# Feed-forward tile loop: completion signalling of the hidden-layer ReLU halves, and placement of the half-residual update on the Vector engine

A Trainium2 kernel in raw Bass, reviewed for correctness before it was run.

## The reference

~~~python
import numpy as np
import jax
import jax.numpy as jnp
def _softmax(x, axis=-1):
    return jax.nn.softmax(x, axis=axis)
def _gelu(x):
    return jax.nn.gelu(x, approximate=True)
def _silu(x):
    return jax.nn.silu(x)
def _sigmoid(x):
    return jax.nn.sigmoid(x)
def _layernorm(x, axis=-1, eps=1e-05):
    m = jnp.mean(x, axis=axis, keepdims=True)
    v = jnp.var(x, axis=axis, keepdims=True)
    return (x - m) / jnp.sqrt(v + eps)
def _scatter_add(tgt, idx, src, axis=0):
    return tgt.at[idx].add(src)
def _segment_sum(src, seg, n):
    return jax.ops.segment_sum(src, seg, n)
kernel_name = 'mk_macaron_d1_jaxref_r8_fa618f'
def setup_inputs(seed: int=0):
    np.random.seed(seed)
    _w = jnp.asarray
    def _L0_attn_setup():
        import jax, jax.numpy as jnp
        import numpy as np
        EMBED_DIM = 128
        NUM_HEADS = 16
        HEAD_DIM = EMBED_DIM // NUM_HEADS
        KERNEL_SIZE = 64
        B, L = (2, 256)
        key = jax.random.key(seed)
        ks = jax.random.split(key, 6)
        x = jax.random.normal(ks[0], (B, L, EMBED_DIM), dtype=jnp.float32)
        qkv_w = jax.random.normal(ks[1], (EMBED_DIM, 3 * EMBED_DIM), dtype=jnp.float32) / np.sqrt(EMBED_DIM)
        qkv_b = jnp.zeros((3 * EMBED_DIM,), dtype=jnp.float32)
        out_w = jax.random.normal(ks[2], (EMBED_DIM, EMBED_DIM), dtype=jnp.float32) / np.sqrt(EMBED_DIM)
        out_b = jnp.zeros((EMBED_DIM,), dtype=jnp.float32)
        proj = jax.random.normal(ks[3], (NUM_HEADS, HEAD_DIM, KERNEL_SIZE), dtype=jnp.float32) / np.sqrt(HEAD_DIM)
        return {'x': x, 'qkv_w': qkv_w, 'qkv_b': qkv_b, 'out_w': out_w, 'out_b': out_b, 'proj': proj}
    _L0_attn_in = _L0_attn_setup()
    def _L0_ffn_setup():
        import jax, jax.numpy as jnp
        import numpy as np
        B, S, D, F, E = (8, 128, 128, 512, 8)
        EPS = 1e-05
        key = jax.random.key(seed)
        ks = jax.random.split(key, 4)
        s = 0.02
        return {'input_features': jax.random.normal(ks[0], (B, S, D), jnp.float32), 'centroids': jax.random.normal(ks[1], (E, D), jnp.float32) * 0.1, 'ln_g': jnp.ones((E, D), jnp.float32), 'ln_b': jnp.zeros((E, D), jnp.float32), 'w1': jax.random.normal(ks[2], (E, D, F), jnp.float32) * s, 'b1': jnp.zeros((E, F), jnp.float32), 'w2': jax.random.normal(ks[3], (E, F, D), jnp.float32) * s, 'b2': jnp.zeros((E, D), jnp.float32)}
    _L0_ffn_in = _L0_ffn_setup()
    _d = {'L0_attn_x': _L0_attn_in['x'], 'L0_attn_qkv_w': _L0_attn_in['qkv_w'], 'L0_attn_qkv_b': _L0_attn_in['qkv_b'], 'L0_attn_out_w': _L0_attn_in['out_w'], 'L0_attn_out_b': _L0_attn_in['out_b'], 'L0_attn_proj': _L0_attn_in['proj'], 'L0_ffn_centroids': _L0_ffn_in['centroids'], 'L0_ffn_ln_g': _L0_ffn_in['ln_g'], 'L0_ffn_ln_b': _L0_ffn_in['ln_b'], 'L0_ffn_w1': _L0_ffn_in['w1'], 'L0_ffn_b1': _L0_ffn_in['b1'], 'L0_ffn_w2': _L0_ffn_in['w2'], 'L0_ffn_b2': _L0_ffn_in['b2']}
    _x0 = _d['L0_attn_x']
    _d['L0_attn_x'] = jax.random.normal(jax.random.fold_in(jax.random.key(seed), 1), (2, 1024, 128), dtype=_x0.dtype)
    del _x0
    return _d
def reference(L0_attn_x, L0_attn_qkv_w, L0_attn_qkv_b, L0_attn_out_w, L0_attn_out_b, L0_attn_proj, L0_ffn_centroids, L0_ffn_ln_g, L0_ffn_ln_b, L0_ffn_w1, L0_ffn_b1, L0_ffn_w2, L0_ffn_b2):
    def _L0_attn_ref(x, qkv_w, qkv_b, out_w, out_b, proj):
        import jax, jax.numpy as jnp
        import numpy as np
        EMBED_DIM = 128
        NUM_HEADS = 16
        HEAD_DIM = EMBED_DIM // NUM_HEADS
        KERNEL_SIZE = 64
        B, L = (2, 256)
        Bn, Ln, E = x.shape
        H, D, M = proj.shape
        qkv = x @ qkv_w + qkv_b
        q, k, v = jnp.split(qkv, 3, axis=-1)
        q = q.reshape(Bn, Ln, H, D).transpose(0, 2, 1, 3)
        k = k.reshape(Bn, Ln, H, D).transpose(0, 2, 1, 3)
        v = v.reshape(Bn, Ln, H, D).transpose(0, 2, 1, 3)
        q_prime = jax.nn.relu(jnp.einsum('bhld,hdm->bhlm', q, proj))
        k_prime = jax.nn.relu(jnp.einsum('bhld,hdm->bhlm', k, proj))
        kv_prod = jnp.einsum('bhlm,bhld->bhlmd', k_prime, v)
        kv_cumsum = jnp.cumsum(kv_prod, axis=2)
        context = jnp.einsum('bhlm,bhlmd->bhld', q_prime, kv_cumsum)
        k_cumsum = jnp.cumsum(k_prime, axis=2)
        norm = jnp.einsum('bhlm,bhlm->bhl', q_prime, k_cumsum)
        out = context / (norm[..., None] + 1e-06)
        out = out.transpose(0, 2, 1, 3).reshape(Bn, Ln, E)
        return out @ out_w + out_b
    def _L0_ffn_ref(input_features, centroids, ln_g, ln_b, w1, b1, w2, b2):
        import jax, jax.numpy as jnp
        import numpy as np
        B, S, D, F, E = (8, 128, 128, 512, 8)
        EPS = 1e-05
        x = input_features.reshape(-1, D)
        aff = jax.lax.stop_gradient(x @ centroids.T)
        eid = jnp.argmax(aff, axis=-1)
        alpha = jax.nn.sigmoid(jnp.sum(x * centroids[eid], axis=-1, keepdims=True))
        mu = jnp.mean(x, axis=-1, keepdims=True)
        var = jnp.mean((x - mu) ** 2, axis=-1, keepdims=True)
        xn = (x - mu) * jax.lax.rsqrt(var + EPS)
        xln = xn * ln_g[eid] + ln_b[eid]
        onehot = jax.nn.one_hot(eid, E, dtype=x.dtype)
        ffn = jnp.zeros_like(x)
        for e in range(E):
            h = jax.nn.relu(xln @ w1[e] + b1[e])
            ffn = ffn + onehot[:, e:e + 1] * (h @ w2[e] + b2[e])
        out = x + alpha * ffn
        return out.reshape(input_features.shape)
    x = L0_attn_x
    x = x + 0.5 * _L0_ffn_ref(_layernorm(x, axis=-1), L0_ffn_centroids, L0_ffn_ln_g, L0_ffn_ln_b, L0_ffn_w1, L0_ffn_b1, L0_ffn_w2, L0_ffn_b2)
    x = x + _L0_attn_ref(_layernorm(x, axis=-1), L0_attn_qkv_w, L0_attn_qkv_b, L0_attn_out_w, L0_attn_out_b, L0_attn_proj)
    x = x + 0.5 * _L0_ffn_ref(_layernorm(x, axis=-1), L0_ffn_centroids, L0_ffn_ln_g, L0_ffn_ln_b, L0_ffn_w1, L0_ffn_b1, L0_ffn_w2, L0_ffn_b2)
    return x
_drawn_inputs = setup_inputs
def setup_inputs(seed=0):
    import zlib
    import numpy as np
    out = dict(_drawn_inputs(seed))
    spreads = {'L0_attn_qkv_b': (0.0, 0.1),
     'L0_attn_out_b': (0.0, 0.1),
     'L0_ffn_ln_g': (1.0, 0.6),
     'L0_ffn_ln_b': (0.0, 2.0),
     'L0_ffn_b1': (0.0, 0.558),
     'L0_ffn_b2': (0.0, 0.1)}
    factors = {}
    for name, (base, spread) in spreads.items():
        noise = np.random.default_rng([zlib.crc32(name.encode()), seed]).standard_normal(out[name].shape)
        drawn = base * np.exp(spread * noise) if base else spread * noise
        out[name] = jnp.asarray(drawn.astype(out[name].dtype))
    for name, factor in factors.items():
        out[name] = (out[name] * factor).astype(out[name].dtype)
    return out
~~~

## The kernel before

This version passed the check below.

Parts that the change does not touch are left out, as marked.

~~~python
from contextlib import ExitStack
import concourse.bass as bass
from concourse import mybir
P = 128
F32 = mybir.dt.float32
I32 = mybir.dt.int32
F32R = mybir.dt.float32r
BF16 = mybir.dt.bfloat16
ALU = mybir.AluOpType
ACT = mybir.ActivationFunctionType
AX_X = mybir.AxisListType.X
LN_EPS = 1e-5
DEN_EPS = 1e-6
class FfnSignals:
    def __init__(self, sem, n):
        self.stats1 = sem(f"stats1_{n}")
        self.aggr1 = sem(f"aggr1_{n}")
        self.dev1 = sem(f"dev1_{n}")
        self.rstd1 = sem(f"rstd1_{n}")
        self.norm1 = sem(f"norm1_{n}")
        self.var2 = sem(f"var2_{n}")
        self.dev2 = sem(f"dev2_{n}")
        self.rstd2 = sem(f"rstd2_{n}")
        self.norm2 = sem(f"norm2_{n}")
        self.xn_stored = sem(f"xn_stored_{n}")
        self.f_turned = sem(f"f_turned_{n}")
        self.f_turned_sb = sem(f"f_turned_sb_{n}")
        self.affinity = sem(f"affinity_{n}")
        self.gate = sem(f"gate_{n}")
        self.route = sem(f"route_{n}")
        self.onehot = sem(f"onehot_{n}")
        self.counts = sem(f"counts_{n}")
        self.table = sem(f"table_{n}")
        self.place_hot = sem(f"place_hot_{n}")
        self.inverse = sem(f"inverse_{n}")
        self.sources = sem(f"sources_{n}")
        self.targets = sem(f"targets_{n}")
        self.weights = sem(f"weights_{n}")
        self.rows_turned = sem(f"rows_turned_{n}")
        self.inputs = sem(f"inputs_{n}")
        self.up = sem(f"up_{n}")
        self.relu_act = sem(f"relu_act_{n}")
        self.relu_dve = sem(f"relu_dve_{n}")
        self.down = sem(f"down_{n}")
        self.rows_out = sem(f"rows_out_{n}")
        self.halved = sem(f"halved_{n}")
        self.result = sem(f"result_{n}")
        self.rows_loaded = [sem(f"rows_loaded{r}_{n}") for r in range(4)]
        self.rows_stored = [sem(f"rows_stored{r}_{n}") for r in range(4)]
        self.mix_loaded = [sem(f"mix_loaded{q}_{n}") for q in range(4)]
def macaron_block(nc, x_in, qkv_w, qkv_b, out_w, out_b, proj, centroids, ln_g, ln_b, w1, b1, w2, b2, out):
    B, L, D = x_in.shape
    H, HD, M = proj.shape
    E, _, F = w1.shape
    NT = B * L // P
    FC = F // P
    NS = (B * L + E * (P - 1)) // P
    NB = 4
    PAIRS = H // 2
    CHUNKS = L // P
    GROUPS = CHUNKS // NB
    assert D == P and F == 4 * P and H * HD == P and 2 * M == P and B * L % P == 0 and GROUPS == 2 and PAIRS == 8
    assert NS % 4 == 3
    assert NT // NB == 4
    AGGR = 6
    W1, W2, B2, B1, GG, BB = 0, F, F + FC * P, F + FC * P + D, F + FC * P + D + FC, F + FC * P + D + FC + 1
    REC = BB + 1
    R_B1, R_G, R_B, R_C, R_QB, NR = 0, E * FC, E * FC + E, E * FC + 2 * E, E * FC + 3 * E, E * FC + 3 * E + 2
    xn_rows = nc.dram_tensor("xn_rows", [NT * P, D], F32, kind="Internal").ap()
    ffn_rows = nc.dram_tensor("ffn_rows", [(NT + NS) * P, D], F32, kind="Internal").ap()
    ctx = ExitStack()
    with ctx:
        def sb(name, shape, dt=F32):
            return ctx.enter_context(nc.sbuf_tensor(name, shape, dt))
        def sem(name):
            return ctx.enter_context(nc.semaphore(name))
        psum = ctx.enter_context(nc.psum_tensor("psum", [P, 8, 512], F32))
# ... lines 78 to 148 left out
        rows_in = sb("rows_in", [P, 4, D])
        rec = sb("rec", [P, 4, REC])
        lnT = sb("lnT", [P, 2, P])
        hid = sb("hid", [P, 2, FC, P])
        rows_out = sb("rows_out", [P, 4, D])
        xa = sb("xa", [P, NB, D])
        loop_space = rec[:, :, :].rearrange("p k r -> p (k r)")
        xaT = loop_space[:, 0:NB * P].rearrange("p (k t) -> p k t", t=P)
        v_raw = loop_space[:, NB * P:2 * NB * P].rearrange("p (k d) -> p k d", d=D)
# ... lines 158 to 222 left out
        block = ctx.enter_context(nc.Block())
        def ring(o):
            return (1 + o) % 4
        def ring_value(i, o):
# ... lines 227 to 229 left out
        LOOP_FROM, LOOP_TO = 5, NS - 2
        WIDE_G = 2 + 2 * PAIRS + 2 * NB
        WIDE_B = GROUPS * WIDE_G - 2
        KEY_ROWS = 1 + 2 * PAIRS
        def wide(b, g, idx):
            return b * WIDE_B + (1 + WIDE_G * g + idx)
        FEATURE_BANKS = 6
# ... lines 237 to 240 left out
        def turn_idx(g):
            return WIDE_G - 1 if g < GROUPS - 1 else WIDE_G - 3
        @block.sync
        def _(sp):
# ... lines 245 to 262 left out
            for n in range(2):
# ... lines 264 to 268 left out
                for o in range(-2, 2):
                    sp.wait_ge(s.rows_stored[ring(o)], ring_value(LOOP_TO, o))
                for q in range(NT // NB):
                    sp.dma_start(mix[:, q * NB:(q + 1) * NB, :],
# ... lines 273 to 281 left out
        def _(pool):
# ... lines 283 to 322 left out
            pool.wait_ge(cols_ready, 1)
            nc.gpsimd.tensor_copy(records[:, :, B1:B1 + FC],
                                  cols[:, R_B1:R_B1 + E * FC].rearrange("p (e c) -> p e c", c=FC)
                                  ).then_inc(records_ready, 1)
# ... lines 327 to 330 left out
            for n in range(2):
                s = ffn[n]
                if n == 1:
                    with pool.Fori(0, B) as b:
                        for g in range(GROUPS):
                            pool.wait_ge(wide_read, b * WIDE_B + (2 + WIDE_G * g))
                            src = v_raw[:, :, :].rearrange("p k (r a d) -> p k r a d", a=2, d=HD)
                            bias = v_bias[:, :].rearrange("p (r a d) -> p r a d", a=2, d=HD)
                            for k in range(NB):
                                nc.gpsimd.tensor_tensor(
                                    v_pair[:, g, k, :, 0:18].rearrange("p r (a d) -> p r a d", a=2)[:, :, :, 0:HD],
                                    src[:, k], bias, ALU.add).then_inc(v_ready, 1)
                                flat = v_head[:, g, k, :, :, :].rearrange("p r a w -> p r (a w)")
                                for a in range(2):
                                    nc.gpsimd.tensor_tensor(flat[:, :, 41 * a:41 * a + HD], src[:, k, :, a, :],
                                                            bias[:, :, a, :], ALU.add).then_inc(v_ready, 1)
                pool.wait_ge(s.xn_stored, 16 * (NT // NB))
                pool.wait_ge(s.sources, 1)
                AHEAD = 4
# ... lines 350 to 366 left out
        def _(act):
# ... lines 368 to 374 left out
            def deviation(out_ap, var_ap, signal):
                nc.scalar.activation(out_ap, var_ap, ACT.Sqrt, bias=eps_col[:, 0:1]).then_inc(signal, 1)
            def blocks(q):
                return slice(q * NB, (q + 1) * NB)
            act.wait_ge(filled, 6)
            nc.scalar.activation(warm[:, :], eps_col[:, :], ACT.Sqrt)
            for n in range(2):
                s = ffn[n]
                for step in range(NT // NB + 1):
                    if n == 0 and step < NT // NB:
                        act.wait_ge(s.aggr1, AGGR * (step + 1))
                        deviation(dev[:, blocks(step)], mv1[:, 1, blocks(step)], s.dev1)
                    q = step - 1
                    if q >= 0:
                        act.wait_ge(s.f_turned, q + 1)
                        nc.scalar.activation(f_turned[:, blocks(q), :], psum[:, q % 2, :], ACT.Copy
                                             ).then_inc(s.f_turned_sb, 1)
                    if n == 1 and step == NT // NB - 1:
                        act.wait_ge(s.aggr1, AGGR * (NT // NB + 1))
                        deviation(dev_f[:, :], mv_f[:, 1, :], s.dev1)
                act.wait_ge(s.var2, 2 if n == 0 else 2 * (NT // NB + 1))
                deviation(dev_b[:, :], var_b[:, NB:NB + NT], s.dev2)
                act.wait_ge(s.rstd2, 1)
                for t in range(NT):
                    nc.scalar.activation(xn[:, t, :], f[:, t, :], ACT.Copy, scale=rstd_b[:, t:t + 1]
                                         ).then_inc(s.norm2, 1)
                act.wait_ge(s.route, 1)
                nc.scalar.activation(alpha[:, :], best[:, :], ACT.Sigmoid).then_inc(s.gate, 1)
                def relu(i, o, par):
                    act.wait_ge(s.up, 2 * (i + o) + 1)
                    for c in range(FC // 2):
                        nc.scalar.activation(hid[:, par, c, :], psum[:, 4 + 2 * par, c * P:(c + 1) * P], ACT.Relu,
                                             bias=rec[:, ring(o), B1 + c:B1 + c + 1]).then_inc(s.relu_act, 1)
                def fetch(i, o):
                    at = act.value_load(owner[0:1, bass.ds(i + o, 1)], min_val=0, max_val=(E - 1) * REC)
                    if not early(i, o, 4):
                        act.wait_ge(s.rows_out, i + (o - 3))
                    flat = records[:, :, :].rearrange("p e r -> p (e r)")
                    nc.scalar.activation(rec[:, ring(o), :], flat[:, bass.ds(at, REC)], ACT.Copy
                                         ).then_inc(s.weights, 1)
                if n == 0:
                    act.wait_ge(experts_loaded, 16 * (2 + FC))
                    act.wait_ge(records_ready, 3)
                act.wait_ge(s.table, 1)
                for o in range(-1, 1):
                    fetch(1, o)
                for o in range(-1, 4):
                    fetch(1, o + 2)
                    relu(1, o, (1 + o) % 2)
                with act.Fori(LOOP_FROM, LOOP_TO - 3, 4) as i:
                    for o in range(4):
                        fetch(i, o + 2)
                        relu(i, o, (1 + o) % 2)
                for o in range(2):
                    relu(LOOP_TO, o, (1 + o) % 2)
                if n == 1:
                    continue
                act.wait_ge(s.rows_out, NS)
                act.wait_ge(w_turned_psum, 1)
                nc.scalar.activation(w_turned[:, :, :], psum[:, 4, 0:2 * P], ACT.Copy).then_inc(w_turned_sb, 1)
                for j in range(4):
                    act.wait_ge(w_feat_psum, j + 1)
# ... lines 437 to 457 left out
                with act.Fori(0, B) as b:
                    for g in range(GROUPS):
                        act.wait_ge(wide_done, wide(b, g, 0) + 1)
                        nc.scalar.activation(v_raw[:, :, :], psum[:, 1, :], ACT.Copy).then_inc(wide_read, 1)
                        for r in range(PAIRS):
                            for a, dst in ((0, qT), (1, kT)):
                                idx = 1 + 2 * r + a
                                act.wait_ge(wide_done, wide(b, g, idx) + 1)
                                nc.scalar.activation(dst[:, r, :], psum[:, wide_bank(idx), :], ACT.Relu,
                                                     bias=b_feat[:, r, a:a + 1]).then_inc(wide_read, 1)
                                if g == 1 and idx == 6:
                                    heads_turn(b, NB * g - 1)
# ... lines 470 to 490 left out
        def _(pe):
            def turn(bank, at, src):
                return nc.tensor.transpose(psum[:, bank, at:at + src.shape[0]], src, ident[0:src.shape[0], 0:src.shape[0]])
            pe.wait_ge(consts, 1)
            pe.wait_ge(small_loaded, 80)
            nc.tensor.transpose(psum[:, 3, 0:NR], rows[:, :], ident[0:NR, 0:NR]).then_inc(cols_psum, 1)
            for n in range(2):
                s = ffn[n]
                def turn_f(q):
                    pe.wait_ge(s.norm1, NB * (q + 1 + n))
                    if q >= 2:
                        pe.wait_ge(s.f_turned_sb, q - 1)
# ... lines 503 to 514 left out
                for q in range(1, NT // NB):
                    if n == 0 or q == 3:
                        affinity(q - 1)
                        turn_f(q)
                    else:
                        turn_f(q)
                        affinity(q - 1)
                last = affinity(NT // NB - 1)
                last.then_inc(s.affinity, 1)
                if n == 0:
                    pe.wait_ge(consts, 11)
                pe.wait_ge(s.onehot, 1)
                hot = onehot[:, :, :].rearrange("p e t -> p (e t)")
                nc.tensor.matmul(psum[:, 3, 0:E * NT], later[:, :], hot, start=True, stop=True)
                nc.tensor.matmul(psum[:, 3, E * NT:2 * E * NT], ones[:, :], hot, start=True, stop=True
                                 ).then_inc(s.counts, 1)
                for q in range(NT // NB):
                    pe.wait_ge(s.place_hot, q + 1)
                    for t in range(q * NB, (q + 1) * NB):
                        last = nc.tensor.matmul(psum[:, 2, 0:3 * (NS + 1)], place_hot[:, t, :],
                                                tile_hot[:, t, :, :].rearrange("p a s -> p (a s)"),
                                                start=(t == 0), stop=(t == NT - 1))
                last.then_inc(s.inverse, 1)
                def turn_rows(i, o, par):
                    pe.wait_ge(s.rows_loaded[ring(o)], ring_value(i, o))
                    turn(par, 0, rows_in[:, ring(o), :]).then_inc(s.rows_turned, 1)
                def up(i, o, par):
                    pe.wait_ge(s.inputs, i + (o + 1))
                    for c in range(FC):
                        last = nc.tensor.matmul(psum[:, 4 + 2 * par + c // 2, (c % 2) * P:(c % 2 + 1) * P],
                                                rec[:, ring(o), W1 + c * P:W1 + (c + 1) * P], lnT[:, par, :],
                                                start=True, stop=True)
                        if c % 2:
                            last.then_inc(s.up, 1)
                def down(i, o, par):
                    pe.wait_ge(s.relu_act, 2 * (i + o) + 2)
                    pe.wait_ge(s.relu_dve, 2 * (i + o) + 2)
                    for c in range(FC):
                        last = nc.tensor.matmul(psum[:, 2 + par, 0:D], hid[:, par, c, :],
                                                rec[:, ring(o), W2 + c * D:W2 + (c + 1) * D],
                                                start=(c == 0), stop=(c == FC - 1))
                    last.then_inc(s.down, 1)
                def tile_step(i, o):
                    up(i, o, (1 + o) % 2)
                    if not (isinstance(i, int) and i + o == NS - 1):
                        turn_rows(i, o + 1, o % 2)
                    if not early(i, o, 1):
                        down(i, o - 1, o % 2)
                pe.wait_ge(s.targets, 1)
                turn_rows(1, -1, 0)
                for o in range(-1, 4):
                    tile_step(1, o)
                with pe.Fori(LOOP_FROM, LOOP_TO - 3, 4) as i:
                    for o in range(4):
                        tile_step(i, o)
                for o in range(2):
                    tile_step(LOOP_TO, o)
                down(LOOP_TO, 1, 0)
                if n == 1:
                    continue
                pe.wait_ge(attn_loaded, 80)
                for a in range(2):
                    last = turn(4, a * P, qkv_sb[:, a * D:(a + 1) * D])
                last.then_inc(w_turned_psum, 1)
                pe.wait_ge(w_turned_sb, 1)
                pe.wait_ge(wide_ready, 1)
# ... lines 581 to 616 left out
                def score(g, k, half):
                    at = slice(k * P, (k + 1) * P)
                    for r in range(4):
                        for a in range(2):
                            last = nc.tensor.matmul(psum[:, 2 + 2 * half + a, r * P:(r + 1) * P],
                                                    kT[64 * a:64 * a + 64, 4 * half + r, at],
                                                    qT[64 * a:64 * a + 64, 4 * half + r, at], start=True, stop=True)
                            if r == 3:
                                last.then_inc(scored, 1)
# ... lines 626 to 724 left out
        def _(dve):
            def norm_stats(source, stats_to, mv, stats_signal, aggr_signal, blocks_before):
# ... lines 727 to 729 left out
                dve.wait_ge(stats_signal, (blocks_before + 1) * NB)
                nc.vector.tensor_tensor(halves[:, 0, :], stats_to[:, :, 1], stats_to[:, :, 4], ALU.add
                                        ).then_inc(aggr_signal, 1)
                nc.vector.tensor_tensor(halves[:, 1, :], stats_to[:, :, 1], stats_to[:, :, 4], ALU.subtract
                                        ).then_inc(aggr_signal, 1)
                nc.vector.tensor_tensor(halves[:, 2, :], stats_to[:, :, 2], stats_to[:, :, 5], ALU.add
                                        ).then_inc(aggr_signal, 1)
                dve.wait_ge(aggr_signal, steps + 3)
                nc.vector.scalar_tensor_tensor(out=halves[:, 3, :], in0=halves[:, 1, :], scalar=0.25,
                                               in1=halves[:, 1, :], op0=ALU.mult, op1=ALU.mult
                                               ).then_inc(aggr_signal, 1)
                nc.vector.tensor_scalar(mv[:, 0, :], halves[:, 0, :], 0.5, None, ALU.mult).then_inc(aggr_signal, 1)
                dve.wait_ge(aggr_signal, steps + 5)
                nc.vector.scalar_tensor_tensor(out=mv[:, 1, :], in0=halves[:, 2, :], scalar=1.0 / D,
                                               in1=halves[:, 3, :], op0=ALU.mult, op1=ALU.add
                                               ).then_inc(aggr_signal, 1)
            def norm_apply(source, dest, mv, dev_, rstd_, dev_signal, rstd_signal, norm_signal, blocks_before):
# ... lines 747 to 749 left out
                for k in range(NB):
                    nc.vector.tensor_scalar(dest(k), source(k), mv[:, 0, k:k + 1], rstd_[:, k:k + 1],
                                            ALU.subtract, ALU.mult).then_inc(norm_signal, 1)
            def tiles_of(data, first):
                return lambda k: data[:, bass.ds(first + k, 1), :].squeeze(1)
            def variance_of_normed(to, shrunk_, var, rstd_, signal, blocks_before):
                nc.vector.tensor_tensor(shrunk_, var, rstd_, ALU.mult).then_inc(signal, 1)
                dve.wait_ge(signal, blocks_before * 2 + 1)
                nc.vector.tensor_tensor(to, shrunk_, rstd_, ALU.mult).then_inc(signal, 1)
            def second_stats(blocks_before):
                norm_stats(tiles_of(x_all, blocks_before * NB), stats_f, mv_f, ffn[1].stats1, ffn[1].aggr1,
                           blocks_before)
            def second_apply(blocks_before):
                norm_apply(tiles_of(x_all, blocks_before * NB), tiles_of(f_all, blocks_before * NB), mv_f,
                           dev_f[:, :], rstd_f[:, :], ffn[1].dev1, ffn[1].rstd1, ffn[1].norm1, blocks_before)
                variance_of_normed(var_b[:, bass.ds(blocks_before * NB, NB)], shrunk_f[:, :], mv_f[:, 1, :],
                                   rstd_f[:, :], ffn[1].var2, blocks_before)
            for n in range(2):
                s = ffn[n]
                if n == 0:
                    for step in range(NT // NB + 1):
                        if step < NT // NB:
                            q = slice(step * NB, (step + 1) * NB)
                            dve.wait_ge(x_loaded[step], 16)
                            norm_stats(tiles_of(x, step * NB), stats[:, q, :], mv1[:, :, q], s.stats1, s.aggr1, step)
                        if step == 1:
                            dve.wait_ge(cols_psum, 1)
                            nc.vector.tensor_copy(cols[:, :], psum[:, 3, 0:NR]).then_inc(cols_ready, 1)
                        if step > 0:
                            q = slice((step - 1) * NB, step * NB)
                            norm_apply(tiles_of(x, (step - 1) * NB), tiles_of(f, (step - 1) * NB), mv1[:, :, q],
                                       dev[:, q], rstd[:, q], s.dev1, s.rstd1, s.norm1, step - 1)
                    variance_of_normed(var_b[:, NB:NB + NT], shrunk[:, :], mv1[:, 1, :], rstd[:, :], s.var2, 0)
                else:
                    second_stats(NT // NB)
                    second_apply(NT // NB)
                route = [0]
                def link(ins, count=1):
                    route[0] += count
                    ins.then_inc(s.route, 1)
                    dve.wait_ge(s.route, route[0])
                def over_t(ap, width):
                    return ap.unsqueeze(2).broadcast_to([P, ap.shape[1], width])
                def over_first(ap, count):
                    return ap.unsqueeze(1).broadcast_to([P, count, ap.shape[1]])
                dve.wait_ge(s.dev2, 1)
                nc.vector.reciprocal(rstd_b[:, :], dev_b[:, :]).then_inc(s.rstd2, 1)
                dve.wait_ge(s.affinity, 1)
                if n == 0:
                    dve.wait_ge(consts, 11)
                aff = psum[:, 2, 0:NT * E].rearrange("p (t e) -> p t e", e=E)
                link(nc.vector.reduce_max(best[:, :], aff, AX_X))
                link(nc.vector.tensor_tensor(is_best[:, :, :], aff, over_t(best[:, :], E), ALU.is_ge))
                link(nc.vector.tensor_tensor(ranked[:, :, :], is_best[:, :, :], over_first(first_rank[:, :], NT), ALU.mult))
                link(nc.vector.reduce_max(best_rank[:, :], ranked[:, :, :], AX_X))
                nc.vector.tensor_tensor(onehot[:, :, :].rearrange("p e t -> p t e"), ranked[:, :, :],
                                        over_t(best_rank[:, :], E), ALU.is_equal).then_inc(s.onehot, 1)
                dve.wait_ge(s.counts, 1)
                dve.wait_ge(s.onehot, 1)
                if n == 0:
                    dve.wait_ge(filled, 9)
                flat = lambda ap: ap.rearrange("p e t -> p (e t)")
                link(nc.vector.tensor_tensor_scan(flat(run[:, :, :]), flat(go_on[:, :, :]),
                                                  psum[:, 3, E * NT:2 * E * NT], 0.0, ALU.mult, ALU.add))
                link(nc.vector.tensor_tensor(over[:, :, :], over_t(run[:, :, NT - 1], NT),
                                             over_first(tile_edges[:, :], E), ALU.is_gt))
                nc.vector.reduce_sum(tiles_e[:, 1:1 + E], over[:, :, :], AX_X).then_inc(s.route, 1)
                link(nc.vector.tensor_tensor(flat(rank_at[:, :, :]), psum[:, 3, 0:E * NT], flat(run[:, :, :]),
                                             ALU.add), 2)
                link(nc.vector.tensor_tensor_scan(tiles_upto[:, :], ones[:, 0:1 + E], tiles_e[:, :], 0.0,
                                                  ALU.mult, ALU.add))
                link(nc.vector.scalar_tensor_tensor(out=placed_at[:, :, :], in0=over_t(tiles_upto[:, 0:E], NT),
                                                    scalar=float(P), in1=rank_at[:, :, :],
                                                    op0=ALU.mult, op1=ALU.add))
                link(nc.vector.tensor_tensor(chosen_at[:, :, :], placed_at[:, :, :], onehot[:, :, :], ALU.mult))
                with nc.allow_low_precision("whole numbers below 4096"):
                    link(nc.vector.reduce_sum(pos[:, :], chosen_at[:, :, :].rearrange("p e t -> p t e"), AX_X))
                nc.vector.tensor_scalar(tile_place[:, 0, :], pos[:, :], P.bit_length() - 1, None,
                                        ALU.logical_shift_right).then_inc(s.route, 1)
                link(nc.vector.tensor_scalar(tile_place[:, 1, :], pos[:, :], P - 1, None, ALU.bitwise_and), 2)
                link(nc.vector.tensor_tensor(tile_hot[:, :, 0, :], over_t(tile_place[:, 0, :], NS + 1),
                                             over_first(slots[:, :], NT), ALU.is_equal))
                nc.vector.tensor_scalar(tile_hot[:, :, 1, :], tile_hot[:, :, 0, :], partition[:, 0:1], None,
                                        ALU.mult)
                nc.vector.tensor_tensor(tile_hot[:, :, 2, :], tile_hot[:, :, 0, :],
                                        over_t(tile_edges[:, :], NS + 1), ALU.mult)
                for q in range(NT // NB):
                    nc.vector.tensor_tensor(place_hot[:, q * NB:(q + 1) * NB, :], over_first(places[:, :], NB),
                                            over_t(tile_place[:, 1, q * NB:(q + 1) * NB], P), ALU.is_equal
                                            ).then_inc(s.place_hot, 1)
                dve.wait_ge(s.inverse, 1)
                inv = psum[:, 2, 0:3 * (NS + 1)].rearrange("p (a s) -> p a s", a=3)
                with nc.allow_low_precision("whole numbers below 4096"):
                    nc.vector.reduce_sum(source[:, :], inv[:, 1:3, :].rearrange("p a s -> p s a"), AX_X
                                         ).then_inc(s.sources, 1)
                link(nc.vector.tensor_tensor(passed[:, :, :], over_t(slots[:, :], E), over_first(tiles_upto[:, 1:1 + E], NS + 1), ALU.is_ge))
                link(nc.vector.reduce_sum(owner_f[:, :], passed[:, :, :], AX_X))
                nc.vector.tensor_scalar(owner[:, :], owner_f[:, :], float(E - 1), float(REC), ALU.min, ALU.mult
                                        ).then_inc(s.table, 1)
                link(nc.vector.tensor_tensor(taken_row[:, :], inv[:, 0, :], spare_row[:, :], ALU.mult))
                link(nc.vector.tensor_tensor(empty_row[:, :], spare_row[:, :], taken_row[:, :], ALU.subtract))
                dve.wait_ge(s.sources, 1)
                nc.vector.tensor_tensor(target[:, :], source[:, :], empty_row[:, :], ALU.add).then_inc(s.targets, 1)
                if n == 0:
                    dve.wait_ge(attn_loaded, 80)
                    nc.vector.tensor_tensor(proj_wide[:, :, :], over_first(proj_sb[:, :], H),
                                            over_t(head_block[:, :], M), ALU.mult).then_inc(wide_ready, 1)
                for q in range(NT // NB):
                    at = slice(q * NB, (q + 1) * NB)
                    nc.vector.scalar_tensor_tensor(out=x[:, at, :], in0=f[:, at, :], scalar=0.5, in1=x[:, at, :],
                                                   op0=ALU.mult, op1=ALU.add).then_inc(s.halved, 1)
                dve.wait_ge(s.gate, 1)
                nc.vector.tensor_scalar(half_alpha[:, :], alpha[:, :], 0.5, None, ALU.mult).then_inc(s.halved, 1)
                def scaled(i, o, par):
                    dve.wait_ge(s.rows_turned, i + (o + 1))
                    dve.wait_ge(s.weights, i + (o + 1))
                    nc.vector.tensor_scalar(lnT[:, par, :], psum[:, par, 0:P], rec[:, ring(o), GG:GG + 1],
                                            rec[:, ring(o), BB:BB + 1], ALU.mult, ALU.add).then_inc(s.inputs, 1)
                def relu(i, o, par):
                    dve.wait_ge(s.up, 2 * (i + o) + 2)
                    for c in range(FC // 2, FC):
                        nc.vector.tensor_scalar(hid[:, par, c, :], psum[:, 5 + 2 * par, (c - 2) * P:(c - 1) * P],
                                                rec[:, ring(o), B1 + c:B1 + c + 1], 0.0, ALU.add, ALU.max
                                                ).then_inc(s.relu_dve, 1)
                def result(i, o, par):
                    dve.wait_ge(s.down, i + (o + 1))
                    if not early(i, o, 4):
                        dve.wait_ge(s.rows_stored[ring(o)], ring_value(i, o - 4))
                    nc.vector.tensor_tensor(rows_out[:, ring(o), :], psum[:, 2 + par, 0:D],
                                            rec[:, ring(o), B2:B2 + D], ALU.add).then_inc(s.rows_out, 1)
                def tile_step(i, o):
                    if not (isinstance(i, int) and i + o == NS - 1):
                        scaled(i, o + 1, o % 2)
                    relu(i, o, (1 + o) % 2)
                    if not early(i, o, 1):
                        result(i, o - 1, o % 2)
                scaled(1, -1, 0)
                for o in range(-1, 4):
                    tile_step(1, o)
                with dve.Fori(LOOP_FROM, LOOP_TO - 3, 4) as i:
                    for o in range(4):
                        tile_step(i, o)
                for o in range(2):
                    tile_step(LOOP_TO, o)
                result(LOOP_TO, 1, 0)
                def split_x(fours_before):
                    dve.wait_ge(x_high_ready, fours_before + 1)
                    nc.vector.tensor_tensor(xaT_low[:, :, :].rearrange("p k t -> p (k t)"), psum[:, 0, :],
                                            xaT_high[:, :, :].rearrange("p k t -> p (k t)").bitcast(F32),
                                            ALU.subtract).then_inc(x_low_ready, 1)
                def add_ffn(q):
                    dve.wait_ge(s.mix_loaded[q], 16)
                    for t in range(q * NB, (q + 1) * NB):
                        nc.vector.scalar_tensor_tensor(out=x[:, t, :], in0=mix[:, t, :], scalar=half_alpha[:, t:t + 1],
                                                       in1=x[:, t, :], op0=ALU.mult, op1=ALU.add
                                                       ).then_inc(s.result, 1)
                if n == 0:
                    for j in range(4):
                        dve.wait_ge(w_high_ready, j + 1)
                        at = slice((j % 2) * 512, (j % 2 + 1) * 512)
                        nc.vector.tensor_tensor(w_low[:, j // 2, at], psum[:, 4 + j, :],
                                                w_high[:, j // 2, at].bitcast(F32), ALU.subtract
                                                ).then_inc(w_low_ready, 1)
                dve.wait_ge(s.halved, NT // NB + 1)
                add_ffn(0)
                if n == 0:
# ... lines 916 to 928 left out
                def mask(b, c, quad):
                    dve.wait_ge(scored, b * (4 * CHUNKS) + (4 * c + quad + 1))
                    nc.vector.tensor_tensor(scores[:, c % 2, quad, :, :],
                                            psum[:, 2 + quad, :].rearrange("p (r t) -> p r t", t=P),
                                            over_first(causal[:, :], NB), ALU.mult).then_inc(masked, 1)
                ctx4 = psum[:, 6, 0:2 * P].rearrange("p (r w) -> p r w", w=32)[:, :, 0:18].rearrange(
                    "p r (a w) -> p r a w", a=2)
                def divide(b, c):
                    dve.wait_ge(o_turned, b * CHUNKS + (c + 1))
                    nc.vector.tensor_scalar(den[:, :, :].unsqueeze(3), ctx4[:, :, :, HD:HD + 1], DEN_EPS, None,
                                            ALU.add).then_inc(den_ready, 1)
                    dve.wait_ge(den_ready, b * CHUNKS + (c + 1))
                    nc.vector.reciprocal(inv_den[:, :, :], den[:, :, :]).then_inc(inv_ready, 1)
                    dve.wait_ge(inv_ready, b * CHUNKS + (c + 1))
                    nc.vector.tensor_tensor(heads_out[:, :, :, :], ctx4[:, :, :, 0:HD],
                                            inv_den[:, :, :].unsqueeze(3).broadcast_to([P, PAIRS, 2, HD]),
                                            ALU.mult).then_inc(heads_ready, 1)
                def add_state(b, c):
                    dve.wait_ge(stateT_done, b * (CHUNKS - 1) + (c + 1))
                    sums = psum[:, 7, 0:2 * P].rearrange("p (h m) -> p h m", m=P)
                    if c == 0:
                        nc.vector.tensor_copy(stateT[:, :, :], sums).then_inc(stateT_added, 1)
                    else:
                        dve.wait_ge(stateT_added, b * (CHUNKS - 1) + c)
                        nc.vector.tensor_tensor(stateT[:, :, :], sums, stateT[:, :, :], ALU.add
                                                ).then_inc(stateT_added, 1)
                def split_state(b, c):
# ... lines 956 to 960 left out
                def add_out(b, c):
                    dve.wait_ge(projected, b * CHUNKS + (c + 1))
                    if c > 0:
                        dve.wait_ge(residual, b * CHUNKS + c)
                    nc.vector.tensor_tensor(proj_out[:, :], psum[:, 6, 0:D], out_bias[:, :], ALU.add
                                            ).then_inc(projected_sb, 1)
                    dve.wait_ge(projected_sb, b * CHUNKS + (c + 1))
                    at = bass.ds(b * CHUNKS + c, 1)
                    nc.vector.tensor_tensor(x[:, at, :], x[:, at, :], proj_out[:, :].unsqueeze(1), ALU.add
                                            ).then_inc(residual, 1)
                with dve.Fori(0, B) as b:
                    nc.vector.memset(state[:, :, :], 0.0).then_inc(state_ready, 1)
                    for g in range(GROUPS):
# ... lines 974 to 985 left out
                        for k in range(NB):
# ... lines 987 to 993 left out
                            if k < NB - 1:
# ... lines 995 to 1001 left out
                                add_out(b, c)
                            else:
                                split_x(blocks)
                                if g == GROUPS - 1:
# ... lines 1006 to 1008 left out
_ORDER = ["L0_attn_x", "L0_attn_qkv_w", "L0_attn_qkv_b", "L0_attn_out_w", "L0_attn_out_b", "L0_attn_proj",
          "L0_ffn_centroids", "L0_ffn_ln_g", "L0_ffn_ln_b", "L0_ffn_w1", "L0_ffn_b1", "L0_ffn_w2", "L0_ffn_b2"]
def kernel(**inputs):
# ... lines 1012 to 1017 left out
    for name in _ORDER:
        a = _np.ascontiguousarray(inputs[name])
        arrays[f"in_{name}"] = a
        args.append(nc.dram_tensor(f"in_{name}", a.shape, _mybir.dt.from_np(a.dtype), kind="ExternalInput").ap())
    shape = tuple(inputs["L0_attn_x"].shape)
    out = nc.dram_tensor("out_x", shape, F32, kind="ExternalOutput").ap()
# ... lines 1024 to 1027 left out
~~~

## The change

The change simplifies the handshake before the down projection. The ScalarE and VectorE halves of the ReLU now report to one semaphore, `hidden`, and TensorE makes a single wait for four increments per tile instead of two waits. It also moves the four `x = 0.5*f + x` updates ahead of routing, directly after the normalised features are ready. There they use VectorE time that would otherwise be spent waiting for the affinity matmuls.

~~~diff
--- before.py
+++ after.py
@@ -38,10 +38,9 @@
         self.weights = sem(f"weights_{n}")
         self.rows_turned = sem(f"rows_turned_{n}")
         self.inputs = sem(f"inputs_{n}")
         self.up = sem(f"up_{n}")
-        self.relu_act = sem(f"relu_act_{n}")
-        self.relu_dve = sem(f"relu_dve_{n}")
+        self.hidden = sem(f"hidden_{n}")
         self.down = sem(f"down_{n}")
         self.rows_out = sem(f"rows_out_{n}")
         self.halved = sem(f"halved_{n}")
         self.result = sem(f"result_{n}")
@@ -403,9 +402,9 @@
                 def relu(i, o, par):
                     act.wait_ge(s.up, 2 * (i + o) + 1)
                     for c in range(FC // 2):
                         nc.scalar.activation(hid[:, par, c, :], psum[:, 4 + 2 * par, c * P:(c + 1) * P], ACT.Relu,
-                                             bias=rec[:, ring(o), B1 + c:B1 + c + 1]).then_inc(s.relu_act, 1)
+                                             bias=rec[:, ring(o), B1 + c:B1 + c + 1]).then_inc(s.hidden, 1)
                 def fetch(i, o):
                     at = act.value_load(owner[0:1, bass.ds(i + o, 1)], min_val=0, max_val=(E - 1) * REC)
                     if not early(i, o, 4):
                         act.wait_ge(s.rows_out, i + (o - 3))
@@ -546,10 +545,9 @@
                                                 start=True, stop=True)
                         if c % 2:
                             last.then_inc(s.up, 1)
                 def down(i, o, par):
-                    pe.wait_ge(s.relu_act, 2 * (i + o) + 2)
-                    pe.wait_ge(s.relu_dve, 2 * (i + o) + 2)
+                    pe.wait_ge(s.hidden, 4 * (i + o) + 4)
                     for c in range(FC):
                         last = nc.tensor.matmul(psum[:, 2 + par, 0:D], hid[:, par, c, :],
                                                 rec[:, ring(o), W2 + c * D:W2 + (c + 1) * D],
                                                 start=(c == 0), stop=(c == FC - 1))
@@ -782,8 +780,13 @@
                     variance_of_normed(var_b[:, NB:NB + NT], shrunk[:, :], mv1[:, 1, :], rstd[:, :], s.var2, 0)
                 else:
                     second_stats(NT // NB)
                     second_apply(NT // NB)
+                dve.wait_ge(s.norm1, NT if n == 0 else NT + NB)
+                for q in range(NT // NB):
+                    at = slice(q * NB, (q + 1) * NB)
+                    nc.vector.scalar_tensor_tensor(out=x[:, at, :], in0=f[:, at, :], scalar=0.5, in1=x[:, at, :],
+                                                   op0=ALU.mult, op1=ALU.add).then_inc(s.halved, 1)
                 route = [0]
                 def link(ins, count=1):
                     route[0] += count
                     ins.then_inc(s.route, 1)
@@ -853,12 +856,8 @@
                 if n == 0:
                     dve.wait_ge(attn_loaded, 80)
                     nc.vector.tensor_tensor(proj_wide[:, :, :], over_first(proj_sb[:, :], H),
                                             over_t(head_block[:, :], M), ALU.mult).then_inc(wide_ready, 1)
-                for q in range(NT // NB):
-                    at = slice(q * NB, (q + 1) * NB)
-                    nc.vector.scalar_tensor_tensor(out=x[:, at, :], in0=f[:, at, :], scalar=0.5, in1=x[:, at, :],
-                                                   op0=ALU.mult, op1=ALU.add).then_inc(s.halved, 1)
                 dve.wait_ge(s.gate, 1)
                 nc.vector.tensor_scalar(half_alpha[:, :], alpha[:, :], 0.5, None, ALU.mult).then_inc(s.halved, 1)
                 def scaled(i, o, par):
                     dve.wait_ge(s.rows_turned, i + (o + 1))
@@ -869,9 +868,9 @@
                     dve.wait_ge(s.up, 2 * (i + o) + 2)
                     for c in range(FC // 2, FC):
                         nc.vector.tensor_scalar(hid[:, par, c, :], psum[:, 5 + 2 * par, (c - 2) * P:(c - 1) * P],
                                                 rec[:, ring(o), B1 + c:B1 + c + 1], 0.0, ALU.add, ALU.max
-                                                ).then_inc(s.relu_dve, 1)
+                                                ).then_inc(s.hidden, 1)
                 def result(i, o, par):
                     dve.wait_ge(s.down, i + (o + 1))
                     if not early(i, o, 4):
                         dve.wait_ge(s.rows_stored[ring(o)], ring_value(i, o - 4))
~~~

## The check

The check is the build for the chip, then a run in the instruction-level simulator with its race detector on. The run must end, and the outputs must be finite and agree with the reference within bounds. The ways it can end:

A. it passes
B. a data race: two accesses to the same memory (SBUF, PSUM or DRAM) that nothing orders, a PSUM bank conflict among them
C. a semaphore race: a wait that different increments can meet, or an increment or clear that is not ordered with a wait and can change what the wait sees
D. deadlock or hang: instructions wait on each other for ever, whether the build finds the cycle, the simulator stops, or the run times out
E. NaN or inf turns up in an output or on the way
F. wrong values: finite, but they differ from the reference by more than the check allows
G. a read of memory that was never written or still holds another tile's data, or an access out of bounds
H. the build refuses the kernel: no space, an operand or instruction that the hardware rules do not allow, or a check of the builder such as low-precision accumulation
I. the chip stops the program with an error

## The review, before the run

**Moved half-residual.**
- `f` is written by VectorE `norm_apply`. The new `dve.wait_ge(s.norm1, NT if n == 0 else NT + NB)` covers all of it.
- For n = 0 there are four blocks of NB = 4, so 16 increments.
- For n = 1 there are five blocks. `turn_f` already waits up to `NB * (q + 1 + n)` = 20, and `var2` expects `2 * (NT // NB + 1)`. So 20 is reachable and is the full total.
- The visible earlier readers and writers of `x` are VectorE instructions and the `x_loaded` DMAs. They precede `norm1` through the stats and deviation chain.
- TensorE and ScalarE only read `f`, and the update does not write it.
- `halved` still totals 4 + 1, which matches `dve.wait_ge(s.halved, NT // NB + 1)`. `add_ffn` stays behind that wait.
- Shapes and dtypes are unchanged. This half looks safe.

**Totals on `hidden`.** Each tile gives two increments from ScalarE and two from VectorE. With NS = 23 that is 92 in all, and the last `down` (tile 22) waits for 4·22 + 4 = 92. No hang comes from the arithmetic, and each pass n has its own semaphore.

**Which increments satisfy the wait.** This place deserves the least trust. `pe.wait_ge(s.hidden, 4 * (i + o) + 4)` is sound only if neither engine can signal tile T+1 before the other has finished tile T. TensorE's `tile_step` issues `up(T+1)`, then `turn_rows(T+2)`, and only then `down(T)`. So both engines may receive tile T+1's input before `down(T)` passes its wait.

*VectorE ahead of ScalarE, T = 5.*
- `down(5)` waits for 24. The intended sum is 12 + 12.
- VectorE tiles 0..6 give 14 and ScalarE tiles 0..4 give 10, which is also 24.
- Before VectorE `relu(6)` come three things:
  - `result(4)` needs `down(4)`, hence only ScalarE `relu(4)`.
  - `scaled(7)` needs `rows_turned` ≥ 8, and `turn_rows(7)` precedes `down(5)` on TensorE. It also needs `weights` ≥ 8, from `fetch(7)`, which ScalarE issues before its own `relu(5)`.
  - `up` ≥ 14 comes from `up(6)`, also before `down(5)`.
- None of these requires ScalarE `relu(5)`.
- TensorE may then read `hid[:, 1, 0:2, :]` while ScalarE is still to write it. This holds in steady state, on every loop trip.
- ScalarE copies a 1158-element record per tile in `fetch`, so it is plausibly the engine that lags.

*ScalarE ahead of VectorE.*
- In steady state `fetch(T+3)` waits for `rows_out` ≥ T. That is `result(T-1)`, which VectorE issues after `relu(T)`, so this direction is closed.
- At the start, `early(i, o, 4)` (body not shown, evidently tile < 4) removes that wait for `fetch(3)`.
- ScalarE tiles 0 and 1 then give 4, which meets `down(0)` without VectorE `relu(0)`. VectorE issues `scaled(1)` first, and that is enough to release `up(1)`.
- At the tail no fetch precedes ScalarE `relu(21)`. 44 from ScalarE plus 40 from VectorE is 84, which meets `down(20)` without VectorE `relu(20)`.

The old code had one producer per semaphore, each waited for `2 * (i + o) + 2`, so neither could stand in for the other. The merged counter loses that. The wait can be met by different sets of increments, so it no longer proves that `hid` is complete.

**Consequences.** The detector should report the ambiguous wait itself. The unordered access to `hid` follows from it. Under real timing the values could come out right or be stale, so wrong values are the less likely first report.

**Other protections that leaned on `down`.** Reuse of ScalarE's half of `hid[:, par]` and of PSUM banks 4 and 6 two tiles later relied on `down(T)` implying that ScalarE's ReLU half had finished. That implication is now weaker too. Rings, DMA waits, the PSUM layout and the builder rules are untouched.

Chances: A 6%, B 17%, C 70%, D 1%, E 1%, F 3%, G 1%, H 1%, I 0%.

Forecast: C

## The result

The version failed with a semaphore race.

~~~text
SemaphoreRace: Activation (I-666) increments semaphore 149:hidden_0 from 4 to 5 and is not ordered after PE (I-1534)'s wait for it >= 4, which can be met by DVE (I-3043) (incremented it to 3), DVE (I-3044) (incremented it to 4) and also by DVE (I-3043) (incremented it to 3) and this update: on hardware the wait may pass after either.
~~~

## The repair

A later version passed the same check. Against the failing version:

~~~diff
--- before.py
+++ after.py
@@ -33,19 +33,20 @@
         self.table = sem(f"table_{n}")
         self.place_hot = sem(f"place_hot_{n}")
         self.inverse = sem(f"inverse_{n}")
         self.sources = sem(f"sources_{n}")
         self.targets = sem(f"targets_{n}")
         self.weights = sem(f"weights_{n}")
         self.rows_turned = sem(f"rows_turned_{n}")
         self.inputs = sem(f"inputs_{n}")
         self.up = sem(f"up_{n}")
-        self.hidden = sem(f"hidden_{n}")
+        self.relu_act = sem(f"relu_act_{n}")
+        self.relu_dve = sem(f"relu_dve_{n}")
         self.down = sem(f"down_{n}")
         self.rows_out = sem(f"rows_out_{n}")
         self.halved = sem(f"halved_{n}")
         self.result = sem(f"result_{n}")
         self.rows_loaded = [sem(f"rows_loaded{r}_{n}") for r in range(4)]
         self.rows_stored = [sem(f"rows_stored{r}_{n}") for r in range(4)]
         self.mix_loaded = [sem(f"mix_loaded{q}_{n}") for q in range(4)]
 def macaron_block(nc, x_in, qkv_w, qkv_b, out_w, out_b, proj, centroids, ln_g, ln_b, w1, b1, w2, b2, out):
     B, L, D = x_in.shape
@@ -397,19 +398,19 @@
                 for t in range(NT):
                     nc.scalar.activation(xn[:, t, :], f[:, t, :], ACT.Copy, scale=rstd_b[:, t:t + 1]
                                          ).then_inc(s.norm2, 1)
                 act.wait_ge(s.route, 1)
                 nc.scalar.activation(alpha[:, :], best[:, :], ACT.Sigmoid).then_inc(s.gate, 1)
                 def relu(i, o, par):
                     act.wait_ge(s.up, 2 * (i + o) + 1)
                     for c in range(FC // 2):
                         nc.scalar.activation(hid[:, par, c, :], psum[:, 4 + 2 * par, c * P:(c + 1) * P], ACT.Relu,
-                                             bias=rec[:, ring(o), B1 + c:B1 + c + 1]).then_inc(s.hidden, 1)
+                                             bias=rec[:, ring(o), B1 + c:B1 + c + 1]).then_inc(s.relu_act, 1)
                 def fetch(i, o):
                     at = act.value_load(owner[0:1, bass.ds(i + o, 1)], min_val=0, max_val=(E - 1) * REC)
                     if not early(i, o, 4):
                         act.wait_ge(s.rows_out, i + (o - 3))
                     flat = records[:, :, :].rearrange("p e r -> p (e r)")
                     nc.scalar.activation(rec[:, ring(o), :], flat[:, bass.ds(at, REC)], ACT.Copy
                                          ).then_inc(s.weights, 1)
                 if n == 0:
                     act.wait_ge(experts_loaded, 16 * (2 + FC))
@@ -540,19 +541,20 @@
                 def up(i, o, par):
                     pe.wait_ge(s.inputs, i + (o + 1))
                     for c in range(FC):
                         last = nc.tensor.matmul(psum[:, 4 + 2 * par + c // 2, (c % 2) * P:(c % 2 + 1) * P],
                                                 rec[:, ring(o), W1 + c * P:W1 + (c + 1) * P], lnT[:, par, :],
                                                 start=True, stop=True)
                         if c % 2:
                             last.then_inc(s.up, 1)
                 def down(i, o, par):
-                    pe.wait_ge(s.hidden, 4 * (i + o) + 4)
+                    pe.wait_ge(s.relu_act, 2 * (i + o) + 2)
+                    pe.wait_ge(s.relu_dve, 2 * (i + o) + 2)
                     for c in range(FC):
                         last = nc.tensor.matmul(psum[:, 2 + par, 0:D], hid[:, par, c, :],
                                                 rec[:, ring(o), W2 + c * D:W2 + (c + 1) * D],
                                                 start=(c == 0), stop=(c == FC - 1))
                     last.then_inc(s.down, 1)
                 def tile_step(i, o):
                     up(i, o, (1 + o) % 2)
                     if not (isinstance(i, int) and i + o == NS - 1):
                         turn_rows(i, o + 1, o % 2)
@@ -863,19 +865,19 @@
                     dve.wait_ge(s.rows_turned, i + (o + 1))
                     dve.wait_ge(s.weights, i + (o + 1))
                     nc.vector.tensor_scalar(lnT[:, par, :], psum[:, par, 0:P], rec[:, ring(o), GG:GG + 1],
                                             rec[:, ring(o), BB:BB + 1], ALU.mult, ALU.add).then_inc(s.inputs, 1)
                 def relu(i, o, par):
                     dve.wait_ge(s.up, 2 * (i + o) + 2)
                     for c in range(FC // 2, FC):
                         nc.vector.tensor_scalar(hid[:, par, c, :], psum[:, 5 + 2 * par, (c - 2) * P:(c - 1) * P],
                                                 rec[:, ring(o), B1 + c:B1 + c + 1], 0.0, ALU.add, ALU.max
-                                                ).then_inc(s.hidden, 1)
+                                                ).then_inc(s.relu_dve, 1)
                 def result(i, o, par):
                     dve.wait_ge(s.down, i + (o + 1))
                     if not early(i, o, 4):
                         dve.wait_ge(s.rows_stored[ring(o)], ring_value(i, o - 4))
                     nc.vector.tensor_tensor(rows_out[:, ring(o), :], psum[:, 2 + par, 0:D],
                                             rec[:, ring(o), B2:B2 + D], ALU.add).then_inc(s.rows_out, 1)
                 def tile_step(i, o):
                     if not (isinstance(i, int) and i + o == NS - 1):
                         scaled(i, o + 1, o % 2)
~~~

## Why

**The fault.** Two engines now add to one counter. ScalarE's `relu` and VectorE's `relu` both end in `.then_inc(s.hidden, 1)`, twice per tile each. TensorE's `down` waits for the sum alone: `pe.wait_ge(s.hidden, 4 * (i + o) + 4)`. The sum does not say which engine contributed, and an engine may already be one tile ahead.

**Which wait the tool names.** `hidden_0` is the semaphore of the pass n = 0. A value of 4 means 4·(i + o) + 4 = 4, so i + o = 0. The PE wait is therefore that of `down` for tile 0. TensorE issues it in `tile_step(1, 0)`, after `up` of tile 1 and `turn_rows` of tile 2.

**Why the wait can be met in two ways.**
- VectorE issues `scaled` of tile 1 before its `relu` of tile 0, because `tile_step` calls `scaled(i, o + 1, ...)` first. TensorE issues `up` of tile 1 before `down` of tile 0. So the `up` count that ScalarE needs for tile 1 can arrive while VectorE's `relu` of tile 0 is still running.
- Between its own `relu` of tile 0 and its `relu` of tile 1, ScalarE has only `fetch` of tile 3 to issue. Its `rows_out` wait would be for 1 + (2 − 3) = 0, so it holds nothing back, whatever `early` returns.

The natural reading of the message follows. ScalarE's two slices of tile 0 bring the counter to 2. VectorE's two slices (I-3043, I-3044) bring it to 3 and 4. ScalarE's first slice of tile 1 (I-666) then raises it to 5. Nothing orders I-666 after I-3044 or after the wait. If I-666 lands first, the sum is 2 + 1 + 1 = 4 and `down` starts before VectorE has written `hid[:, 0, 3, :]`.

**What the message leaves open.** It does not say who made increments 1 and 2. In the other reading, all four came from VectorE's tiles 0 and 1, and I-666 is ScalarE's first slice of tile 0. The code allows that too: before its `relu` of tile 1 VectorE issues `scaled` of tile 2, which needs `weights` ≥ 3, and ScalarE supplies that with `fetch` of tile 2, just before its own `relu` of tile 0. The defect and the cure are the same in both readings. The result prints this one finding, so the run shows neither the later trips nor any wrong output.

**The repair.** It restores `relu_act` and `relu_dve`, each incremented by one engine, and the pair of waits for `2 * (i + o) + 2`. One engine works through its tiles in order. Its counter can therefore reach 2T + 2 only when its own slices of tiles 0 to T are done, and a later tile of the other engine cannot stand in. This cures the fault, since the wait again proves that all four slices of `hid` are written.

**What has nothing to do with it.** The other half of the change is `dve.wait_ge(s.norm1, NT if n == 0 else NT + NB)` and the four half-residual updates placed ahead of routing. The repair leaves them in place, and the repaired version passed, so the move is not a cause.

## On a chip

Yes, it could: when one engine runs far enough ahead, TensorE could multiply by a `hid` slice not yet written for that tile, which holds unwritten bytes or the data of an earlier tile, and rows could come out wrong. If VectorE is the engine ahead, `up` of tile T+2 could also write the PSUM bank that ScalarE's `relu` of tile T is still reading, a collision that the Trainium skill, "PSUM — Partial Sum Buffer", says raises a hardware error. This rests on the code and on the Trainium skill, "Trainium Architecture — The Big Picture", which says that engines run in parallel and synchronise only through semaphores. How often the timing would bring it about is not shown.

## The review in hindsight

The forecast was right. The step that decided it was to ask not whether the totals agree (they do, 92 against 92) but "Which increments satisfy the wait", and to trace `tile_step` far enough to see `up(T+1)` issued before `down(T)`.

The review gave first place to VectorE ahead of ScalarE in steady state. The tool stopped earlier, at the wait for tile 0. On the natural reading, that is the review's start-up case with ScalarE ahead, in a milder form. The review let ScalarE supply all four increments, while the tool needed only one VectorE slice to be replaced.

One step could have rested on less. The review says that `early(i, o, 4)` "removes that wait for `fetch(3)`" and infers, correctly for this tile, from a body that is not shown. The printed formula is enough: 1 + (2 − 3) = 0, so that wait would hold nothing back even if it were issued.

## What to carry to other kernels

When two semaphores with different producers are merged into one, matching totals show at most that enough increments exist to meet the wait. Ask whether any producer can post an increment for the next trip before another has finished the current one; if so, the sum can be met by the wrong set. In a pipelined loop, look for work on tile T+1 issued ahead of the wait for tile T. The Trainium skill, "DMA: Bandwidth & Descriptors", describes the same arithmetic for two DMAs in flight on one semaphore, with stale data seen on trn2.
